# Hand-synchronised five-engine kernel for layernorm, RMS-normed attention and a gated feed-forward branch

A Trainium2 kernel in raw Bass, reviewed for correctness before it was run.

## The reference

~~~python
import numpy as np
import jax
import jax.numpy as jnp
def _softmax(x, axis=-1):
    return jax.nn.softmax(x, axis=axis)
def _gelu(x):
    return jax.nn.gelu(x, approximate=True)
def _silu(x):
    return jax.nn.silu(x)
def _sigmoid(x):
    return jax.nn.sigmoid(x)
def _layernorm(x, axis=-1, eps=1e-05):
    m = jnp.mean(x, axis=axis, keepdims=True)
    v = jnp.var(x, axis=axis, keepdims=True)
    return (x - m) / jnp.sqrt(v + eps)
def _scatter_add(tgt, idx, src, axis=0):
    return tgt.at[idx].add(src)
def _segment_sum(src, seg, n):
    return jax.ops.segment_sum(src, seg, n)
kernel_name = 'mk_recurrent_d1_jaxref_r8_2fecbe'
def setup_inputs(seed: int=0):
    np.random.seed(seed)
    _w = jnp.asarray
    def _L0_attn_setup():
        import jax, jax.numpy as jnp
        import numpy as np
        D = 128
        H = 16
        HD = D // H
        EPS = 1e-06
        def rms_norm(x, w):
            xf = x.astype(jnp.float32)
            rms = jnp.sqrt(jnp.mean(xf * xf, axis=-1, keepdims=True) + EPS)
            return (xf / rms * w.astype(jnp.float32)).astype(x.dtype)
        key = jax.random.key(seed)
        ks = jax.random.split(key, 6)
        B, S = (2, 256)
        x = jax.random.normal(ks[0], (B, S, D), dtype=jnp.float32)
        Wqkv = jax.random.normal(ks[1], (3 * D, D), dtype=jnp.float32) * (1.0 / np.sqrt(D))
        bqkv = jax.random.normal(ks[2], (3 * D,), dtype=jnp.float32) * 0.02
        Wproj = jax.random.normal(ks[3], (D, D), dtype=jnp.float32) * (1.0 / np.sqrt(D))
        bproj = jax.random.normal(ks[4], (D,), dtype=jnp.float32) * 0.02
        qn_w = jnp.ones((HD,), dtype=jnp.float32)
        kn_w = jnp.ones((HD,), dtype=jnp.float32)
        return {'x': x, 'Wqkv': Wqkv, 'bqkv': bqkv, 'Wproj': Wproj, 'bproj': bproj, 'qn_w': qn_w, 'kn_w': kn_w}
    _L0_attn_in = _L0_attn_setup()
    def _L0_ffn_setup():
        import jax, jax.numpy as jnp
        import numpy as np
        DIM = 128
        HIDDEN = 384
        SCALE = 1.0 / 127.0
        def _dequant(w_int, dtype):
            return w_int.astype(dtype) * jnp.asarray(SCALE, dtype)
        key = jax.random.key(seed)
        k_x, k_g, k_u, k_d = jax.random.split(key, 4)
        x = jax.random.normal(k_x, (4, 256, DIM), dtype=jnp.float32)
        w_gate = jax.random.randint(k_g, (HIDDEN, DIM), -127, 128, dtype=jnp.int32)
        w_up = jax.random.randint(k_u, (HIDDEN, DIM), -127, 128, dtype=jnp.int32)
        w_down = jax.random.randint(k_d, (DIM, HIDDEN), -127, 128, dtype=jnp.int32)
        return {'x': x, 'w_gate': w_gate, 'w_up': w_up, 'w_down': w_down}
    _L0_ffn_in = _L0_ffn_setup()
    _d = {'L0_attn_x': _L0_attn_in['x'], 'L0_attn_Wqkv': _L0_attn_in['Wqkv'], 'L0_attn_bqkv': _L0_attn_in['bqkv'], 'L0_attn_Wproj': _L0_attn_in['Wproj'], 'L0_attn_bproj': _L0_attn_in['bproj'], 'L0_attn_qn_w': _L0_attn_in['qn_w'], 'L0_attn_kn_w': _L0_attn_in['kn_w'], 'L0_ffn_w_gate': _L0_ffn_in['w_gate'], 'L0_ffn_w_up': _L0_ffn_in['w_up'], 'L0_ffn_w_down': _L0_ffn_in['w_down']}
    _x0 = _d['L0_attn_x']
    _d['L0_attn_x'] = jax.random.normal(jax.random.fold_in(jax.random.key(seed), 1), (4, 1024, 128), dtype=_x0.dtype)
    del _x0
    return _d
def reference(L0_attn_x, L0_attn_Wqkv, L0_attn_bqkv, L0_attn_Wproj, L0_attn_bproj, L0_attn_qn_w, L0_attn_kn_w, L0_ffn_w_gate, L0_ffn_w_up, L0_ffn_w_down):
    def _L0_attn_ref(x, Wqkv, bqkv, Wproj, bproj, qn_w, kn_w):
        import jax, jax.numpy as jnp
        import numpy as np
        D = 128
        H = 16
        HD = D // H
        EPS = 1e-06
        def rms_norm(x, w):
            xf = x.astype(jnp.float32)
            rms = jnp.sqrt(jnp.mean(xf * xf, axis=-1, keepdims=True) + EPS)
            return (xf / rms * w.astype(jnp.float32)).astype(x.dtype)
        B, S, _ = x.shape
        qkv = x @ Wqkv.T + bqkv
        qkv = qkv.reshape(B, S, 3, H, HD)
        q, k, v = (qkv[:, :, 0], qkv[:, :, 1], qkv[:, :, 2])
        q = rms_norm(q, qn_w)
        k = rms_norm(k, kn_w)
        q = q.transpose(0, 2, 1, 3)
        k = k.transpose(0, 2, 1, 3)
        v = v.transpose(0, 2, 1, 3)
        scale = 1.0 / np.sqrt(HD)
        scores = jnp.einsum('bhsd,bhtd->bhst', q, k) * scale
        attn = jax.nn.softmax(scores, axis=-1)
        out = jnp.einsum('bhst,bhtd->bhsd', attn, v)
        out = out.transpose(0, 2, 1, 3).reshape(B, S, D)
        return out @ Wproj.T + bproj
    def _L0_ffn_ref(x, w_gate, w_up, w_down):
        import jax, jax.numpy as jnp
        import numpy as np
        DIM = 128
        HIDDEN = 384
        SCALE = 1.0 / 127.0
        def _dequant(w_int, dtype):
            return w_int.astype(dtype) * jnp.asarray(SCALE, dtype)
        wg = _dequant(w_gate, x.dtype)
        wu = _dequant(w_up, x.dtype)
        wd = _dequant(w_down, x.dtype)
        gate = jnp.einsum('bsd,hd->bsh', x, wg)
        up = jnp.einsum('bsd,hd->bsh', x, wu)
        h = jax.nn.silu(gate) * up
        return jnp.einsum('bsh,dh->bsd', h, wd)
    x = L0_attn_x
    xn = _layernorm(x, axis=-1)
    s = _L0_attn_ref(xn, L0_attn_Wqkv, L0_attn_bqkv, L0_attn_Wproj, L0_attn_bproj, L0_attn_qn_w, L0_attn_kn_w)
    g = _silu(_L0_ffn_ref(xn, L0_ffn_w_gate, L0_ffn_w_up, L0_ffn_w_down))
    x = x + s * g
    return x
_drawn_inputs = setup_inputs
def setup_inputs(seed=0):
    import zlib
    import numpy as np
    out = dict(_drawn_inputs(seed))
    spreads = {'L0_attn_qn_w': (1.0, 0.2), 'L0_attn_kn_w': (1.0, 0.2)}
    factors = {}
    for name, (base, spread) in spreads.items():
        noise = np.random.default_rng([zlib.crc32(name.encode()), seed]).standard_normal(out[name].shape)
        drawn = base * np.exp(spread * noise) if base else spread * noise
        out[name] = jnp.asarray(drawn.astype(out[name].dtype))
    for name, factor in factors.items():
        out[name] = (out[name] * factor).astype(out[name].dtype)
    return out
~~~

## The kernel

A first version; none has passed the check yet.

The kernel computes `x + attention(layernorm(x)) * silu(ffn(layernorm(x)))` over eight units of 512 tokens, with every engine programmed by hand and ordered by semaphores. Q and K are split into three bf16 parts, so one 75-row bf16 matmul gives scores of fp32 accuracy. The scores are made transposed, so exp output feeds the V matmul directly, and a ones column in V yields the softmax denominator. Preparation, FFN and output jobs share one PSUM bank on a fixed timetable inside the attention steps, and a guarded path computes row maxima only when the norm weights make an unshifted exp unsafe.

~~~python
from contextlib import ExitStack
import concourse.bass as bass
from concourse import mybir
F32 = mybir.dt.float32
BF16 = mybir.dt.bfloat16
I32 = mybir.dt.int32
U32 = mybir.dt.uint32
ALU = mybir.AluOpType
ACT = mybir.ActivationFunctionType
AX_X = mybir.AxisListType.X
AX_XY = mybir.AxisListType.XY
P = 128
D = 128
H = 16
HD = D // H
HIDDEN = 384
HC = HIDDEN // P
B, S = 4, 1024
UNIT = 512
T = UNIT // P
UNITS = B * S // UNIT
QUADS = H // 4
KT = S // P
STEPS = QUADS * KT
GROUPS = 2 * STEPS
PARTS = 3
ROWS = PARTS * PARTS * HD
KROWS = ROWS + PARTS
SRING = 3
PRING = 8
VW = 32
LN_EPS = 1e-5
RMS_EPS = 1e-6
W_SCALE = 1.0 / 127.0
SCORE_SCALE = HD ** -0.5
SAFE_BOUND = 60.0
RSQRT_MAGIC = 1597463007.0
NORM_STEP = 1
POST_JOBS = [(1, "heads", 3), (3, "attnT", 0), (4, "proj", 0)]
HEAD_JOBS = [(9, "heads", 0), (17, "heads", 1), (25, "heads", 2)]
PREP_JOBS = [(2, "xT", 0), (5, "qkv", 0), (6, "qkv", 1), (7, "qkv", 2), (8, "qkv", 3), (14, "qT", 0), (15, "kT", 1)]
FFN_JOBS = [(10, "gate", 0), (11, "gate", 1), (12, "gate", 2), (16, "up", 0), (18, "up", 1), (19, "up", 2),
            (26, "down", 0)]
TANH_GATE_GROUP = 30
TANH_Y_GROUP = 58
class Jobs:
    def __init__(self, jobs, before):
        self.order = [(name, arg) for _, name, arg in sorted(jobs)]
        self.steps = [step for step, _, _ in sorted(jobs)]
        self.before = before
    def free(self, name, arg=0):
        return self.before + self.order.index((name, arg))
    def filled(self, name, arg=0):
        return self.before + self.order.index((name, arg)) + 1
    def at(self, step):
        return [job for job, s in zip(self.order, self.steps) if s == step]
def jobs_of(post, prep, before):
    return Jobs(FFN_JOBS + HEAD_JOBS + POST_JOBS * post + PREP_JOBS * prep, before)
BODY_JOBS = len(FFN_JOBS) + len(HEAD_JOBS)
LAST_JOBS = Jobs(POST_JOBS, UNITS * (BODY_JOBS + len(PREP_JOBS)) + (UNITS - 1) * len(POST_JOBS))
def slot_of(g):
    return 1 if g == GROUPS - 1 else g % SRING
def last_user(g):
    slot = slot_of(g)
    return next(k for k in range(g - 1, g - 6, -1) if slot_of(k % GROUPS) == slot)
def attention_ffn(nc, x, WqkvT, bqkv, WprojT, bproj, qn_w, kn_w, w_gateT, w_upT, w_downT, out, force_general=False):
    with ExitStack() as ctx:
        def sb(name, shape, dt=F32):
            return ctx.enter_context(nc.sbuf_tensor(name, shape, dt))
        def sem(name):
            return ctx.enter_context(nc.semaphore(name))
        q_parts = nc.dram_tensor("q_parts", (UNITS, H, PARTS, HD, UNIT), BF16, kind="Internal").ap()
        k_parts = nc.dram_tensor("k_parts", (B, H, PARTS, HD, S), BF16, kind="Internal").ap()
        shifts = nc.dram_tensor("shifts", (UNITS, PARTS, H, UNIT), BF16, kind="Internal").ap()
        scores = ctx.enter_context(nc.psum_tensor("scores", [P, SRING, 2, 512], F32))
        heads_o = ctx.enter_context(nc.psum_tensor("heads_o", [P, UNIT], F32))
        misc = ctx.enter_context(nc.psum_tensor("misc", [P, 512], F32))
        x_all = sb("x_all", [P, UNITS * T, D])
        xT_all = sb("xT_all", [P, UNITS * UNIT])
        v_all = sb("v_all", [P, UNITS * T, D])
        k_ring = sb("k_ring", [KROWS, QUADS, 4, S], BF16)
        q_ring = sb("q_ring", [KROWS, QUADS, 4, UNIT], BF16)
        v_ring = sb("v_ring", [P, QUADS, KT, 4, VW])
        probs = sb("probs", [P, PRING, 2, UNIT])
        ident = sb("ident", [P, P])
        wqkv = sb("wqkv", [P, 3 * D])
        bqkv_b = sb("bqkv_b", [P, 3 * D])
        wproj = sb("wproj", [P, D])
        bproj_b = sb("bproj_b", [P, D])
        norm_w = sb("norm_w", [P, 2])
        norm_rows = sb("norm_rows", [1, 2, HD])
        bound = sb("bound", [1, HD + 2])
        unsafe = sb("unsafe", [1, 1], I32)
        w_ffn = sb("w_ffn", [P, 3, HIDDEN])
        early = probs[:].rearrange("p a b c -> p (a b c)")
        w_int = early[:, 0:3 * HIDDEN].bitcast(I32).rearrange("p (w h) -> p w h", w=3)
        zero_words = UNITS * PARTS * H * UNIT // P // 2
        zeros = early[:, 3 * HIDDEN:3 * HIDDEN + zero_words]
        stats = sb("stats", [P, T, 6])
        mv = sb("mv", [P, T, 2])
        rs_x = sb("rs_x", [P, P])
        rs_y = sb("rs_y", [P, P])
        rs_t = sb("rs_t", [P, P])
        xn = sb("xn", [P, T, D])
        xT = sb("xT", [P, UNIT])
        qk = sb("qk", [P, T, 2 * D])
        qk_sq = sb("qk_sq", [P, T, 2 * D])
        qkn = qk_sq
        qk_full = sb("qk_full", [P, UNIT])
        qk_rest = sb("qk_rest", [P, UNIT])
        parts = sb("parts", [P, 2, PARTS, UNIT], BF16)
        gate = sb("gate", [P, HC, UNIT])
        tanh_gate = sb("tanh_gate", [P, HC, UNIT])
        y = sb("y", [P, UNIT])
        tanh_y = sb("tanh_y", [P, UNIT])
        g2 = sb("g2", [P, UNIT])
        o_sb = sb("o_sb", [P, UNIT])
        denom_r = sb("denom_r", [P, T * 4])
        attn = sb("attn", [P, T, D])
        attnT = sb("attnT", [P, UNIT])
        joined = sb("joined", [P, UNIT])
        joined_x = sb("joined_x", [P, T, D])
        row_max = sb("row_max", [P, T])
        shift_rest = sb("shift_rest", [P, T])
        shift_parts = sb("shift_parts", [P, PARTS, T], BF16)
        class PrepSems:
            def __init__(self, tag):
                self.misc_filled = sem(tag + "misc_filled")
                self.misc_free = sem(tag + "misc_free")
                self.xn_ready = sem(tag + "xn_ready")
                self.xT_kept = sem(tag + "xT_kept")
                self.sq_ready = sem(tag + "sq_ready")
                self.rms_ready = sem(tag + "rms_ready")
                self.qkn_ready = sem(tag + "qkn_ready")
                self.parts_ready = sem(tag + "parts_ready")
                self.parts_stored = sem(tag + "parts_stored")
        main = PrepSems("")
        general = PrepSems("g_")
        w_loaded = sem("w_loaded")
        x_first = sem("x_first")
        x_rest = sem("x_rest")
        ident_zero = sem("ident_zero")
        ident_ready = sem("ident_ready")
        ones_set = sem("ones_set")
        w_ready = sem("w_ready")
        bound_ready = sem("bound_ready")
        shifts_zero = sem("shifts_zero")
        kq_loaded = [sem(f"kq_loaded{q}") for q in range(QUADS)]
        v_loaded = [sem(f"v_loaded{q}") for q in range(QUADS)]
        v_turns = sem("v_turns")
        scores_ready = sem("scores_ready")
        probs_ready = sem("probs_ready")
        probs_used = sem("probs_used")
        o_free = sem("o_free")
        tanh_done = sem("tanh_done")
        out_ready = sem("out_ready")
        out_stored = sem("out_stored")
        g_loaded = sem("g_loaded")
        g_scores = sem("g_scores")
        g_max = sem("g_max")
        g_shift = sem("g_shift")
        g_stored = sem("g_stored")
        g_over = sem("g_over")
        PARTS_STORED = 2 * PARTS * 16
        W_DMAS = 11
        HEAD_DMAS = 1 + PARTS
        KQ_DMAS = 4 * HEAD_DMAS + 1
        ENGINES = 5
        x_v = x.rearrange("b (t p) c -> p (b t) c", p=P)
        out_v = out.rearrange("b (u t p) c -> (b u) p t c", p=P, t=T)
        def need(engine, semaphore, value):
            if not isinstance(value, int) or value > 0:
                engine.wait_ge(semaphore, value)
        block = ctx.enter_context(nc.Block())
        def run_bodies(engine, body):
            n_prep, n_post = len(PREP_JOBS), len(POST_JOBS)
            n_own = len(FFN_JOBS) + len(HEAD_JOBS)
            before = 2 * n_prep
            body(0, jobs_of(0, 1, before), post=False, prep=True, first=True)
            before += n_own + n_prep
            with engine.Fori(0, UNITS - 3) as k:
                body(k + 1, jobs_of(1, 1, k * (n_own + n_prep + n_post) + before), post=True, prep=True, first=False)
            before += (UNITS - 3) * (n_own + n_prep + n_post)
            with engine.Fori(0, 2) as k:
                body(k + UNITS - 2, jobs_of(1, 0, k * (n_own + n_post) + before), post=True, prep=False, first=False)
        def general_path(engine, run):
            engine.wait_ge(bound_ready, 1)
            flag = engine.value_load(unsafe[0:1, 0:1], min_val=0, max_val=1)
            with engine.If(flag > 0):
                run()
                engine.wait_ge(g_over, ENGINES)
        @block.sync
        def _(sp):
            for u in range(UNITS):
                sp.dma_start(x_all[:, u * T:(u + 1) * T, :], x_v[:, u * T:(u + 1) * T, :]).then_inc(
                    x_first if u < 2 else x_rest, 16)
                if u == 1:
                    sp.dma_start(norm_rows[0:1, 0, :], qn_w[0:1, 0:HD]).then_inc(w_loaded, 16)
                    sp.dma_start(norm_rows[0:1, 1, :], kn_w[0:1, 0:HD]).then_inc(w_loaded, 16)
                    sp.dma_start(norm_w[:, 0:1], qn_w.rearrange("a p -> p a")).then_inc(w_loaded, 16)
                    sp.dma_start(norm_w[:, 1:2], kn_w.rearrange("a p -> p a")).then_inc(w_loaded, 16)
                    sp.dma_start(wqkv[:], WqkvT).then_inc(w_loaded, 16)
                    sp.dma_start(bqkv_b[:], bqkv.partition_broadcast(P)).then_inc(w_loaded, 16)
                    sp.dma_start(wproj[:], WprojT).then_inc(w_loaded, 16)
                    sp.dma_start(bproj_b[:], bproj.partition_broadcast(P)).then_inc(w_loaded, 16)
                    sp.dma_start(w_int[:, 0, :], w_gateT).then_inc(w_loaded, 16)
                    sp.dma_start(w_int[:, 1, :], w_upT).then_inc(w_loaded, 16)
                    sp.dma_start(w_int[:, 2, :], w_downT).then_inc(w_loaded, 16)
            sp.wait_ge(ones_set, 1)
            sp.dma_start(shifts.rearrange("u a h s -> (u a h s)").rearrange("(p f) -> p f", p=P),
                         zeros.bitcast(BF16)).then_inc(shifts_zero, 16)
            def store_parts(u, s):
                for m in range(2):
                    sp.wait_ge(s.parts_ready, u * 2 + m + 1)
                    for part in range(PARTS):
                        if m == 0:
                            dst = q_parts[bass.ds(u, 1), :, part, :, :].rearrange("a h d s -> h d (a s)")
                        else:
                            dst = k_parts[bass.ds(u // 2, 1), :, part, :, bass.ds(u % 2 * UNIT, UNIT)].rearrange(
                                "a h d s -> h d (a s)")
                        sp.dma_start(dst, parts[:, m, part, :]).then_inc(s.parts_stored, 16)
            def load_head(i, slot, h_of, j, done):
                kb = k_parts[bass.ds(i // 2, 1), h_of, :, :, :].rearrange("a h c d s -> (a h) (c d) s")
                qb = q_parts[bass.ds(i, 1), h_of, :, :, :].rearrange("e h a d s -> (e h) a d s")
                rows_k = k_ring[0:ROWS, slot, j, :]
                sp.dma_start(rows_k, kb.broadcast_to([PARTS, PARTS * HD, S])).then_inc(done, 16)
                for a in range(PARTS):
                    sp.dma_start(q_ring[a * PARTS * HD:(a + 1) * PARTS * HD, slot, j, :],
                                 qb[:, a, :, :].broadcast_to([PARTS, HD, UNIT])).then_inc(done, 16)
            def load_quads(i, prepped, first=False):
                sp.wait_ge(main.parts_stored, prepped * PARTS_STORED)
                for q in range(QUADS):
                    if not first:
                        sp.wait_ge(probs_used, (i - 1) * STEPS + KT * (q + 1))
                    for j in range(4):
                        load_head(i, q, slice(4 * q + j, 4 * q + j + 1), j, kq_loaded[q])
                    sp.dma_start(q_ring[ROWS:KROWS, q, :, :], shifts[bass.ds(i, 1), :, 4 * q:4 * q + 4, :].rearrange(
                        "u a h s -> (u a) h s")).then_inc(kq_loaded[q], 16)
            def store_out(i):
                sp.wait_ge(out_ready, i + 1)
                sp.dma_start(out_v[bass.ds(i, 1)].rearrange("a p t c -> p (a t) c"), joined_x[:]).then_inc(out_stored, 16)
            sp.wait_ge(shifts_zero, 16)
            def run_general():
                with sp.Fori(0, UNITS) as u:
                    store_parts(u, general)
                sp.wait_ge(general.parts_stored, UNITS * PARTS_STORED)
                with sp.Fori(0, UNITS) as u:
                    with sp.Fori(0, H) as h:
                        n = u * H + h
                        load_head(u, 0, bass.ds(h, 1), 0, g_loaded)
                        sp.wait_ge(g_shift, n + 1)
                        dst = shifts[bass.ds(u, 1), :, bass.ds(h, 1), :].rearrange("u a h (t p) -> p (u a h) t", p=P)
                        for a in range(PARTS):
                            sp.dma_start(dst[:, a, :], shift_parts[:, a, :], allow_slow_non_contiguous=True
                                         ).then_inc(g_stored, 16)
                sp.wait_ge(g_stored, UNITS * H * PARTS * 16)
                sp.drain().then_inc(g_over, 1)
            general_path(sp, run_general)
            for u in range(2):
                store_parts(u, main)
            def body(i, jobs, post, prep, first):
                load_quads(i, i + 2 if prep else UNITS, first)
                if post:
                    store_out(i - 1)
                if prep:
                    store_parts(i + 2, main)
            run_bodies(sp, body)
            store_out(UNITS - 1)
            sp.wait_ge(out_stored, UNITS * 16)
            sp.wait_ge(main.parts_stored, UNITS * PARTS_STORED)
        @block.gpsimd
        def _(pool):
            nc.gpsimd.memset(ident[:], 0.0).then_inc(ident_zero, 1)
            pool.wait_ge(ident_zero, 1)
            nc.gpsimd.affine_select(out=ident[:], in_=ident[:], compare_op=ALU.not_equal, fill=1.0, base=0,
                                    pattern=[[-1, P]], channel_multiplier=1).then_inc(ident_ready, 1)
            def square_and_norm(u, jobs, s):
                pool.wait_ge(s.misc_free, jobs.filled("xT"))
                nc.gpsimd.tensor_copy(xT_all[:, bass.ds(u * UNIT, UNIT)], xT[:]).then_inc(s.xT_kept, 1)
                pool.wait_ge(s.misc_free, jobs.filled("qkv", T - 1))
                nc.gpsimd.tensor_tensor(qk_sq[:], qk[:], qk[:], ALU.mult).then_inc(s.sq_ready, 1)
                pool.wait_ge(s.rms_ready, u + 1)
                heads = qk[:].rearrange("p t (h d) -> p (t h) d", d=HD)
                nc.gpsimd.tensor_tensor(qkn[:].rearrange("p t (h d) -> p (t h) d", d=HD), heads,
                                        rs_y[:].unsqueeze(2).broadcast_to(heads.shape), ALU.mult
                                        ).then_inc(s.qkn_ready, 1)
            def load_v(i, first):
                for q in range(QUADS):
                    if not first:
                        pool.wait_ge(probs_used, (i - 1) * STEPS + KT * (q + 1))
                        pool.sem_inc(v_turns, 1)
                    for t in range(KT):
                        src = v_all[:, bass.ds(i // 2 * KT + t, 1), 4 * q * HD:4 * (q + 1) * HD]
                        move = nc.gpsimd.tensor_copy(v_ring[:, q, t, :, 0:HD],
                                                     src.rearrange("p t (h d) -> p (t h) d", d=HD))
                    move.then_inc(v_loaded[q], 1)
            def run_general():
                with pool.Fori(0, UNITS) as u:
                    square_and_norm(u, Jobs(PREP_JOBS, u * len(PREP_JOBS)), general)
                pool.drain().then_inc(g_over, 1)
            general_path(pool, run_general)
            for u in range(2):
                square_and_norm(u, Jobs(PREP_JOBS, u * len(PREP_JOBS)), main)
            pool.wait_ge(ones_set, 1)
            def body(i, jobs, post, prep, first):
                load_v(i, first)
                if prep:
                    square_and_norm(i + 2, jobs, main)
            run_bodies(pool, body)
        @block.tensor
        def _(pe):
            def transposed(tiles, dst=misc):
                for t, tile in enumerate(tiles):
                    last = nc.tensor.transpose(dst[:, t * P:(t + 1) * P], tile, ident[:])
                return last
            def job(name, arg, i, u, jobs, s):
                need(pe, s.misc_free, jobs.free(name, arg))
                if name == "xT":
                    pe.wait_ge(s.xn_ready, u + 1)
                    last = transposed([xn[:, t, :] for t in range(T)])
                elif name == "qkv":
                    last = nc.tensor.matmul(misc[:, 0:3 * D], xT[:, arg * P:(arg + 1) * P], wqkv[:],
                                            start=True, stop=True)
                elif name in ("qT", "kT"):
                    if name == "qT":
                        pe.wait_ge(s.qkn_ready, u + 1)
                    last = transposed([qkn[:, t, arg * D:(arg + 1) * D] for t in range(T)])
                elif name in ("gate", "up"):
                    if (name, arg) == ("gate", 0):
                        pe.wait_ge(s.xT_kept, i + 1)
                    w = w_ffn[:, 0 if name == "gate" else 1, arg * P:(arg + 1) * P]
                    last = nc.tensor.matmul(misc[:], w, xT_all[:, bass.ds(i * UNIT, UNIT)], start=True, stop=True)
                elif name == "down":
                    for t in range(T):
                        for c in range(HC):
                            last = nc.tensor.matmul(misc[:, t * D:(t + 1) * D], gate[:, c, t * P:(t + 1) * P],
                                                    w_ffn[:, 2, c * D:(c + 1) * D], start=c == 0, stop=c == HC - 1)
                elif name == "heads":
                    done = i * QUADS if arg == QUADS - 1 else i * QUADS + arg + 1
                    pe.wait_ge(o_free, done)
                    last = transposed([o_sb[:, t * P:(t + 1) * P] for t in range(T)])
                elif name == "attnT":
                    last = transposed([attn[:, t, :] for t in range(T)])
                else:
                    for t in range(T):
                        last = nc.tensor.matmul(misc[:, t * D:(t + 1) * D], attnT[:, t * P:(t + 1) * P], wproj[:],
                                                start=True, stop=True)
                last.then_inc(s.misc_filled, 1)
            pe.wait_ge(ident_ready, 1)
            pe.wait_ge(w_loaded, W_DMAS * 16)
            pe.wait_ge(w_ready, 1)
            def run_general():
                with pe.Fori(0, UNITS) as u:
                    jobs = Jobs(PREP_JOBS, u * len(PREP_JOBS))
                    for name, arg in jobs.order:
                        job(name, arg, None, u, jobs, general)
                with pe.Fori(0, UNITS * H) as n:
                    pe.wait_ge(g_loaded, (n + 1) * (HEAD_DMAS * 16))
                    for t in range(T):
                        if t < 2:
                            pe.wait_ge(g_shift, n)
                        else:
                            pe.wait_ge(g_max, n * T + t - 1)
                        for half in range(2):
                            last = nc.tensor.matmul(scores[:, t % 2, half, :], q_ring[0:ROWS, 0, 0, t * P:(t + 1) * P],
                                                    k_ring[0:ROWS, 0, 0, half * 512:(half + 1) * 512],
                                                    start=True, stop=True)
                        last.then_inc(g_scores, 1)
                pe.drain().then_inc(g_over, 1)
            general_path(pe, run_general)
            for u in range(2):
                jobs = Jobs(PREP_JOBS, u * len(PREP_JOBS))
                for name, arg in jobs.order:
                    job(name, arg, None, u, jobs, main)
            def score_group(g, i, first):
                q, t, pair = g // (2 * KT), g // 2 % KT, g % 2
                if g % (2 * KT) == 0:
                    pe.wait_ge(kq_loaded[q], (i + 1) * (KQ_DMAS * 16))
                if not first or last_user(g) >= 0:
                    pe.wait_ge(probs_ready, i * GROUPS + last_user(g) + 1)
                for k in range(2):
                    j = 2 * pair + k
                    last = nc.tensor.matmul(scores[:, slot_of(g), k, :], k_ring[:, q, j, t * P:(t + 1) * P],
                                            q_ring[:, q, j, :], start=True, stop=True)
                last.then_inc(scores_ready, 1)
            def weigh_v(n, i):
                q, t = n // KT, n % KT
                if t == 0:
                    pe.wait_ge(v_loaded[q], i + 1)
                    need(pe, o_free, i * QUADS + q)
                pe.wait_ge(probs_ready, i * GROUPS + 2 * n + 2)
                for j in range(4):
                    last = nc.tensor.matmul(heads_o[j * VW:(j + 1) * VW, :], v_ring[:, q, t, j, :],
                                            probs[:, (2 * n + j // 2) % PRING, j % 2, :],
                                            start=t == 0, stop=t == KT - 1)
                last.then_inc(probs_used, 1)
            def body(i, jobs, post, prep, first):
                score_group(0, i, first)
                for n in range(STEPS):
                    score_group(2 * n + 1, i, first)
                    if n < STEPS - 1:
                        score_group(2 * n + 2, i, first)
                    if n > 0:
                        weigh_v(n - 1, i)
                    elif post:
                        weigh_v(STEPS - 1, i - 1)
                    for name, arg in jobs.at(n):
                        job(name, arg, i, i + 2, jobs, main)
            run_bodies(pe, body)
            weigh_v(STEPS - 1, UNITS - 1)
            for name, arg in LAST_JOBS.order:
                job(name, arg, UNITS, None, LAST_JOBS, main)
        @block.scalar
        def _(act):
            def run_general():
                act.drain().then_inc(g_over, 1)
            general_path(act, run_general)
            def body(i, jobs, post, prep, first):
                for g in range(GROUPS):
                    if g == TANH_GATE_GROUP:
                        act.wait_ge(main.misc_free, jobs.filled("gate", HC - 1))
                        nc.scalar.activation(tanh_gate[:], gate[:], ACT.Tanh, scale=0.5).then_inc(tanh_done, 1)
                    if g == TANH_Y_GROUP:
                        act.wait_ge(main.misc_free, jobs.filled("down"))
                        nc.scalar.activation(tanh_y[:], y[:], ACT.Tanh, scale=0.5).then_inc(tanh_done, 1)
                    act.wait_ge(scores_ready, i * GROUPS + g + 1)
                    if not first or g >= PRING:
                        act.wait_ge(probs_used, i * STEPS + (g - PRING) // 2 + 1)
                    nc.scalar.activation(probs[:, g % PRING, :, :], scores[:, slot_of(g), :, :], ACT.Exp,
                                         scale=SCORE_SCALE).then_inc(probs_ready, 1)
            run_bodies(act, body)
        @block.vector
        def _(dve):
            def rsqrt(val, n):
                x_, y_, t_ = rs_x[:, 0:n], rs_y[:, 0:n], rs_t[:, 0:n]
                nc.vector.tensor_scalar(t_.bitcast(U32), x_.bitcast(U32), 1, None, ALU.logical_shift_right)
                dve.drain()
                nc.vector.tensor_scalar(y_.bitcast(I32), t_.bitcast(I32), -1.0, RSQRT_MAGIC, ALU.mult, ALU.add)
                dve.drain()
                for _ in range(3):
                    nc.vector.scalar_tensor_tensor(t_, y_, -0.5, y_, ALU.mult, ALU.mult)
                    dve.drain()
                    nc.vector.tensor_tensor(t_, t_, x_, ALU.mult)
                    dve.drain()
                    last = nc.vector.scalar_tensor_tensor(y_, t_, 1.5, y_, ALU.add, ALU.mult)
                    dve.drain()
                return last
            def norm_x(u, s):
                for t in range(T):
                    nc.vector.bn_stats(stats[:, t, :], x_all[:, bass.ds(u * T + t, 1), :])
                dve.drain()
                for t in range(T):
                    nc.vector.bn_aggr(mv[:, t, :], stats[:, t, :])
                dve.drain()
                nc.vector.tensor_scalar(rs_x[:, 0:T], mv[:, :, 1], LN_EPS, None, ALU.add)
                dve.drain()
                rsqrt(None, T)
                for t in range(T):
                    last = nc.vector.tensor_scalar(xn[:, t:t + 1, :], x_all[:, bass.ds(u * T + t, 1), :],
                                                   mv[:, t, 0:1], rs_y[:, t:t + 1], ALU.subtract, ALU.mult)
                last.then_inc(s.xn_ready, 1)
            def rms(u, s):
                dve.wait_ge(s.sq_ready, u + 1)
                nc.vector.tensor_reduce(rs_t[:], qk_sq[:].rearrange("p t (h d) -> p (t h) d", d=HD), AX_X, ALU.add)
                dve.drain()
                nc.vector.tensor_scalar(rs_x[:], rs_t[:], 1.0 / HD, RMS_EPS, ALU.mult, ALU.add)
                dve.drain()
                rsqrt(None, P)
                nc.vector.engine_nop().then_inc(s.rms_ready, 1)
            def split(m, s):
                nc.vector.tensor_scalar(qk_full[:], misc[:], norm_w[:, m:m + 1], None, ALU.mult
                                        ).then_inc(s.misc_free, 1)
                dve.drain()
                nc.vector.tensor_copy(parts[:, m, 0, :], qk_full[:])
                dve.drain()
                nc.vector.tensor_tensor(qk_rest[:], qk_full[:], parts[:, m, 0, :], ALU.subtract)
                dve.drain()
                nc.vector.tensor_copy(parts[:, m, 1, :], qk_rest[:])
                dve.drain()
                nc.vector.tensor_tensor(parts[:, m, 2, :], qk_rest[:], parts[:, m, 1, :], ALU.subtract
                                        ).then_inc(s.parts_ready, 1)
            def flat(tile):
                return tile[:].rearrange("p a b -> p (a b)")
            def job(name, arg, i, u, jobs, s):
                dve.wait_ge(s.misc_filled, jobs.filled(name, arg))
                if name == "xT":
                    need(dve, s.xT_kept, u)
                    nc.vector.tensor_copy(xT[:], misc[:]).then_inc(s.misc_free, 1)
                elif name == "qkv":
                    nc.vector.tensor_tensor(qk[:, arg, :], misc[:, 0:2 * D], bqkv_b[:, 0:2 * D], ALU.add)
                    nc.vector.tensor_tensor(v_all[:, bass.ds(u * T + arg, 1), :], misc[:, 2 * D:3 * D].unsqueeze(1),
                                            bqkv_b[:, 2 * D:3 * D].unsqueeze(1), ALU.add).then_inc(s.misc_free, 1)
                    if arg == T - 1:
                        rms(u, s)
                elif name in ("qT", "kT"):
                    if name == "qT":
                        need(dve, s.parts_stored, u * PARTS_STORED)
                    split(arg, s)
                elif name == "gate":
                    nc.vector.tensor_copy(gate[:, arg, :], misc[:]).then_inc(s.misc_free, 1)
                elif name == "up":
                    if arg == 0:
                        dve.wait_ge(tanh_done, i * 2 + 1)
                        nc.vector.scalar_tensor_tensor(flat(tanh_gate), flat(tanh_gate), 1.0, flat(gate),
                                                       ALU.add, ALU.mult)
                        dve.drain()
                    nc.vector.scalar_tensor_tensor(gate[:, arg, :], tanh_gate[:, arg, :], 0.5, misc[:],
                                                   ALU.mult, ALU.mult).then_inc(s.misc_free, 1)
                elif name == "down":
                    nc.vector.tensor_copy(y[:], misc[:]).then_inc(s.misc_free, 1)
                elif name == "heads":
                    sums = misc[:].rearrange("p (t j m) -> p t j m", t=T, m=VW)
                    nc.vector.reciprocal(denom_r[:], misc[:].rearrange("p (n m) -> p n m", m=VW)[:, :, HD])
                    dve.drain()
                    r = denom_r[:].rearrange("p (t j) -> p t j", t=T).unsqueeze(3).broadcast_to([P, T, 4, HD])
                    nc.vector.tensor_tensor(
                        attn[:, :, 4 * arg * HD:4 * (arg + 1) * HD].rearrange("p t (j d) -> p t j d", d=HD),
                        sums[:, :, :, 0:HD], r, ALU.mult).then_inc(s.misc_free, 1)
                elif name == "attnT":
                    nc.vector.tensor_copy(attnT[:], misc[:]).then_inc(s.misc_free, 1)
                else:
                    bias = bproj_b[:].unsqueeze(1).broadcast_to([P, T, D])
                    nc.vector.tensor_tensor(joined[:].rearrange("p (t c) -> p t c", t=T),
                                            misc[:].rearrange("p (t c) -> p t c", t=T), bias, ALU.add
                                            ).then_inc(s.misc_free, 1)
                    dve.drain()
                    nc.vector.scalar_tensor_tensor(joined[:], joined[:], 0.5, g2[:], ALU.mult, ALU.mult)
                    dve.drain()
                    need(dve, out_stored, (i - 1) * 16)
                    nc.vector.tensor_tensor(joined_x[:], joined[:].rearrange("p (t c) -> p t c", t=T),
                                            x_all[:, bass.ds((i - 1) * T, T), :], ALU.add).then_inc(out_ready, 1)
            def gate_of_y(i):
                dve.wait_ge(tanh_done, i * 2 + 2)
                nc.vector.scalar_tensor_tensor(g2[:], tanh_y[:], 1.0, y[:], ALU.add, ALU.mult)
                dve.drain()
            def take_heads(q, i):
                dve.wait_ge(probs_used, i * STEPS + KT * (q + 1))
                nc.vector.tensor_copy(o_sb[:], heads_o[:]).then_inc(o_free, 1)
            nc.vector.memset(zeros, 0.0)
            nc.vector.memset(k_ring[64:KROWS, :, :, :], 1.0)
            nc.vector.memset(v_ring[:], 0.0)
            dve.drain()
            nc.vector.memset(v_ring[:, :, :, :, HD:HD + 1], 1.0).then_inc(ones_set, 1)
            dve.wait_ge(w_loaded, W_DMAS * 16)
            nc.vector.tensor_tensor(bound[0:1, 0:HD], norm_rows[0:1, 0, :], norm_rows[0:1, 1, :], ALU.mult)
            dve.drain()
            nc.vector.tensor_reduce(bound[0:1, HD:HD + 1], bound[0:1, 0:HD], AX_X, ALU.max,
                                    apply_absolute_value=True)
            dve.drain()
            nc.vector.tensor_scalar(bound[0:1, HD + 1:HD + 2], bound[0:1, HD:HD + 1],
                                    -1.0 if force_general else SAFE_BOUND / HD ** 0.5, None, ALU.is_le)
            dve.drain()
            nc.vector.tensor_scalar(unsafe[:], bound[0:1, HD + 1:HD + 2], -1.0, 1.0, ALU.mult, ALU.add
                                    ).then_inc(bound_ready, 1)
            nc.vector.tensor_scalar(w_ffn[:], w_int, W_SCALE, None, ALU.mult).then_inc(w_ready, 1)
            dve.wait_ge(x_first, 2 * 16)
            def run_general():
                dve.wait_ge(x_rest, (UNITS - 2) * 16)
                with dve.Fori(0, UNITS) as u:
                    norm_x(u, general)
                    jobs = Jobs(PREP_JOBS, u * len(PREP_JOBS))
                    for name, arg in jobs.order:
                        job(name, arg, None, u, jobs, general)
                with dve.Fori(0, UNITS * H) as n:
                    for t in range(T):
                        dve.wait_ge(g_scores, n * T + t + 1)
                        nc.vector.tensor_reduce(row_max[:, t:t + 1], scores[:, t % 2, :, :], AX_XY, ALU.max
                                                ).then_inc(g_max, 1)
                    dve.drain()
                    dve.wait_ge(g_stored, n * (PARTS * 16))
                    nc.vector.tensor_scalar(shift_parts[:, 0, :], row_max[:], -1.0, None, ALU.mult)
                    dve.drain()
                    nc.vector.scalar_tensor_tensor(shift_rest[:], row_max[:], -1.0, shift_parts[:, 0, :],
                                                   ALU.mult, ALU.subtract)
                    dve.drain()
                    nc.vector.tensor_copy(shift_parts[:, 1, :], shift_rest[:])
                    dve.drain()
                    nc.vector.tensor_tensor(shift_parts[:, 2, :], shift_rest[:], shift_parts[:, 1, :],
                                            ALU.subtract).then_inc(g_shift, 1)
                dve.drain().then_inc(g_over, 1)
            general_path(dve, run_general)
            for u in range(2):
                norm_x(u, main)
                jobs = Jobs(PREP_JOBS, u * len(PREP_JOBS))
                for name, arg in jobs.order:
                    job(name, arg, None, u, jobs, main)
            dve.wait_ge(x_rest, (UNITS - 2) * 16)
            def body(i, jobs, post, prep, first):
                for n in range(STEPS):
                    if n == 0 and post:
                        take_heads(QUADS - 1, i - 1)
                    elif n and n % KT == 0:
                        take_heads(n // KT - 1, i)
                    if n == NORM_STEP and prep:
                        norm_x(i + 2, main)
                    for name, arg in jobs.at(n):
                        job(name, arg, i, i + 2, jobs, main)
                gate_of_y(i)
            run_bodies(dve, body)
            take_heads(QUADS - 1, UNITS - 1)
            for name, arg in LAST_JOBS.order:
                job(name, arg, UNITS, None, LAST_JOBS, main)
def kernel(**inputs):
    import numpy as np
    import concourse.bacc as bacc
    from concourse.bass_utils import run_bass_kernel_spmd
    w_down = inputs["L0_ffn_w_down"]
    laid_out = {
        "x": inputs["L0_attn_x"],
        "WqkvT": inputs["L0_attn_Wqkv"].T,
        "bqkv": inputs["L0_attn_bqkv"],
        "WprojT": inputs["L0_attn_Wproj"].T,
        "bproj": inputs["L0_attn_bproj"],
        "qn_w": np.tile(np.asarray(inputs["L0_attn_qn_w"]), H)[None, :],
        "kn_w": np.tile(np.asarray(inputs["L0_attn_kn_w"]), H)[None, :],
        "w_gateT": inputs["L0_ffn_w_gate"].T,
        "w_upT": inputs["L0_ffn_w_up"].T,
        "w_downT": np.asarray(w_down).reshape(D, HC, P).transpose(2, 1, 0).reshape(P, HC * D),
    }
    nc = bacc.Bacc("TRN2", target_bir_lowering=False, num_devices=1)
    arrays, args = {}, []
    for name, a in laid_out.items():
        a = np.ascontiguousarray(a)
        arrays[f"in_{name}"] = a
        args.append(nc.dram_tensor(f"in_{name}", a.shape, mybir.dt.from_np(a.dtype), kind="ExternalInput").ap())
    out = nc.dram_tensor("out_0", (B, S, D), F32, kind="ExternalOutput").ap()
    attention_ffn(nc, *args, out)
    r = run_bass_kernel_spmd(nc, [arrays], core_ids=[0])
    return r.results[0]["out_0"]
~~~

## The check

The check is the build for the chip, then a run in the instruction-level simulator with its race detector on. The run must end, and the outputs must be finite and agree with the reference within bounds. The ways it can end:

A. it passes
B. a data race: two accesses to the same memory (SBUF, PSUM or DRAM) that nothing orders, a PSUM bank conflict among them
C. a semaphore race: a wait that different increments can meet, or an increment or clear that is not ordered with a wait and can change what the wait sees
D. deadlock or hang: instructions wait on each other for ever, whether the build finds the cycle, the simulator stops, or the run times out
E. NaN or inf turns up in an output or on the way
F. wrong values: finite, but they differ from the reference by more than the check allows
G. a read of memory that was never written or still holds another tile's data, or an access out of bounds
H. the build refuses the kernel: no space, an operand or instruction that the hardware rules do not allow, or a check of the builder such as low-precision accumulation
I. the chip stops the program with an error

## The review, before the run

**Space.** PSUM is `scores` at six banks plus `heads_o` and `misc`, exactly eight. The SBUF tensors sum to about 209.9 KB per partition. The Trainium skill's SBUF page leaves about 208 KiB after the descriptor scratch, so they fit with about 3 KB spare.

**The `misc` bank.** PE waits on `jobs.free` and DVE on `jobs.filled`. The counts are 14 prologue jobs, 17 in body 0, five bodies of 20 and two of 13, which gives 157. `LAST_JOBS` starts at 8·17 + 7·3 = 157. All job steps are distinct, so both engines walk one order.

**Score ring.** `slot_of(63)` is 1. `last_user` gives -4, -1, -2 for groups 0, 1, 2, and 61 for group 63. Each names the true previous user, and PE waits on `probs_ready` for it.

**Probs ring.** ACT waits for `(g - PRING)//2 + 1` weighed steps. Since 64 is a multiple of 8, the ring carries over units correctly.

**Early aliases in `probs`.** `w_int` is read before `w_ready`, which PE awaits. `zeros` is read by the DMA behind `shifts_zero`. SP waits for that before any `kq_loaded` increment, so ACT's first write follows both.

**K, Q and V rings.** SP and Pool wait for `(i - 1) * STEPS + KT * (q + 1)`, the last V matmul of that quad. The score matmuls precede it on PE. Each quad gets 4·4 + 1 = 17 DMAs, or 272 increments, and PE waits for the full total. No later increment can be issued before that wait. `k_ring` rows 72–74 keep the ones, and `q_ring` rows 72–74 receive zeros, so all 75 rows are written.

**DRAM parts.** Loads of unit i wait for `(i+2)*96` (unit 7 for `8*96`), exactly what has been issued, and cover both halves of its batch. DVE waits for `u * PARTS_STORED` before rewriting `parts`.

**Shared work buffers.**
- `rs_y`, `qk` and `qkn`: Pool's reads reach DVE through `qkn_ready`, PE's qT job and `misc_filled`.
- `xT`: guarded by `xT_kept` and the filled qkv jobs.
- `gate`, `tanh_gate`, `y`: ordered by `tanh_done` and `misc_free`.
- `o_sb`: each heads job finishes before the next `take_heads`.
- `joined_x`: guarded by `out_stored`.

**Same-engine reads after writes.** The Trainium skill's VectorE page says program order alone is not enough. The dependent DVE pairs have `dve.drain()` or a wait through another engine. The `gate` to `up` pair is covered by the `tanh_done` chain.

**Deadlock.** ACT's tanh at group 30 needs the step-12 gate job, while PE first needs group 30 finished at step 16. Group 58 needs the step-26 job, and PE first depends on it at step 30. At step 8 DVE calls `take_heads` before qkv 3, and PE's `weigh_v(7)` needs nothing from that job. SP loads quad 0 of a unit before waiting on quad 3 of the previous one. No cycle is found.

**PSUM accumulation.** The four `heads_o` groups lie in separate 32-partition quadrants. The Trainium skill's PSUM page says starting one quadrant's group leaves the others alone. The `down` groups run one after another on disjoint columns.

**Numerics.** All nine products of bf16 parts are summed. Three Newton steps take the magic seed to fp32 accuracy. Half-tanh gives silu. The drawn norm weights keep the bound far below 21.2, so the guarded path stays unrun, and exp is safe without a shift.

**Least trust.** The builder's acceptance of some forms cannot be proved from this code. Examples are `sp.dma_start(rows_k, kb.broadcast_to([PARTS, PARTS * HD, S]))`, where a 72×1024 target takes a 3×24×1024 source, and `bn_stats` on a `[P,1,128]` view. Element counts and order agree in both. The unrun general path must still build, with nested loops and register-held slices.

Chances: A 0.68, B 0.07, C 0.03, D 0.04, E 0.01, F 0.03, G 0.02, H 0.11, I 0.01.

Forecast: A

## The result

The version passed the check.

## Why

There is one run and it passed, with no earlier try and no run with a part left out. The reasons below come from reading the code, and the pass agrees with them.

**Score ring.** There are three slots and 64 groups per unit, so the ring does not close evenly. `slot_of` moves group 63 to slot 1, and `last_user` searches backwards for the group that really held the slot. For groups 0, 1 and 2 it gives -4, -1 and -2, that is groups 60, 63 and 62 of the previous unit. PE then waits for `i * GROUPS + last_user(g) + 1` on `probs_ready`. A fixed `g - SRING` would have made group 1 wait for group 62 while the exp of group 63 could still be reading slot 1.

**Probs ring.** ACT waits for `i * STEPS + (g - PRING) // 2 + 1`. For group 0 of a later unit this is `32i - 3`, which means step 28 of the unit before. That step used groups 56 and 57, and group 56 held slot 0. One fewer would name step 27, which comes before the V matmul that reads the slot.

**The `misc` bank.** PE and DVE take jobs from the same sorted list. The totals are 14 for the prologue, 17 for body 0, 5 × 20 and 2 × 13, which is 157. `LAST_JOBS` begins at 8 × 17 + 7 × 3 = 157. A wrong constant in `run_bodies` would have given a stall or an early release at a loop boundary.

**`qk_sq` and `qkn` are one tensor.** Pool writes the squares, DVE reduces them, and Pool overwrites them after `pool.wait_ge(s.rms_ready, u + 1)`. That increment sits on `nc.vector.engine_nop()`, behind the last `dve.drain()` in `rsqrt`. The reduce has finished and `rs_y` is complete by then. The next unit's squares come after its last qkv job, which follows the previous `kT` transposes through `misc`.

**DRAM parts.** `load_quads` waits for `prepped * PARTS_STORED`. In bodies 0 to 6 this is (i + 2) × 96, the total for units 0 to i + 1 and all that SP has issued so far; body 7 waits for the same 8 × 96 as body 6. No later DMA can fill the count early, and both halves of the batch's K are included. Waiting for i + 1 units would, for even i, have let K be read before its second half was stored.

**Early data inside `probs`.** `w_int` takes words 0 to 1151 and `zeros` takes 1152 to 1919, so they are disjoint. DVE reads `w_int` before `w_ready`. SP waits for `shifts_zero` before any ring load. PE needs both before its first score group, and ACT's first exp needs that group.

**`heads_o`.** `take_heads` waits for the quad's eight V steps. The next quad's first `start` matmul waits for `o_free` at `i * QUADS + q`. The four heads of a quad write separate 32-partition ranges, so their `start` flags do not meet.

**Numerics.** `k_ring` holds three copies of the 24 part rows and `q_ring` holds each Q part three times. The 72 rows therefore sum all nine products, and three rows of ones meet zero shifts.

**Not settled.** The norm weights are drawn as `exp(0.2 * noise)`, so by the code the largest product lies far below 60/√8 ≈ 21.2. The guarded path was built but, on that reading, not run. Its semaphores and values are unproved. The `v_turns` semaphore is incremented and nothing waits on it, and its purpose cannot be read from the code.

## On a chip

The pass leaves open the timing of DMAs against engines and the real precision of exp and tanh on a chip. Exp has been measured on trn2 at up to 165 ULP off, over inputs in [1,2). The speed of the kernel is also unknown, since no chip run is shown.

## The review in hindsight

The forecast was right. The deciding step was putting numbers on the rings and counters: "`last_user` gives -4, -1, -2 for groups 0, 1, 2", and the job total of 157 matched against `LAST_JOBS`. Those are among the places where a loop boundary could break the order.

One gap is real. The review covered `rs_y`, `qk` and `qkn` through `qkn_ready`, but did not say that `qkn = qk_sq`, nor trace `rms_ready`. The overwrite by Pool depends on that semaphore. The line holds, so the verdict did not suffer.

The 0.11 left for a build refusal rested on operand forms such as the broadcast into `rows_k`. The build accepted them, which the code alone could not show. The remark that the guarded path must still build was sound, and the path remains not run.

## What to carry to other kernels

When a ring's length does not divide the number of turns in a loop body, work out the true last user of each slot across the loop boundary and check that the wait names it. When several DMAs share one semaphore, check that each wait equals the full total that can have been issued before the wait is met, because a partial count does not say which transfer landed. Where two names alias one tensor, trace the semaphore between the last reader under one name and the first writer under the other. A pass says little about a branch that the test inputs do not take.
